# A change to a kernel

A Trainium2 kernel in raw Bass. Each change is traced through the code before it is run; then its result is given, and at the end why.

## The inputs

From the reference program:

~~~python
kernel_name = 'mk_vit_tower_d1_tok_img512_r4_c966cf'
~~~

The reference program's inputs, by name, type and shape:

~~~text
x: float32 [64, 3, 224, 224]
L0_tok_W: float32 [128, 2352]
L0_tok_b: float32 [128]
L0_tok_class_token: float32 [1, 128]
L0_tok_pos_embed: float32 [65, 128]
L0_attn_Wq: float32 [128, 128]
L0_attn_bq: float32 [128]
L0_attn_Wk: float32 [128, 128]
L0_attn_bk: float32 [128]
L0_attn_Wv: float32 [128, 128]
L0_attn_bv: float32 [128]
L0_attn_Wo: float32 [128, 128]
L0_attn_bo: float32 [128]
L0_ffn_ln_scale: float32 [128]
L0_ffn_ln_bias: float32 [128]
L0_ffn_shared_in_w: float32 [512, 128]
L0_ffn_shared_out_w: float32 [128, 256]
L0_ffn_shared_out_b: float32 [128]
L0_ffn_expert_in_w: float32 [512, 128]
L0_ffn_expert_out_weight: float32 [8, 128, 256]
L0_ffn_expert_out_bias: float32 [8, 128]
L0_ffn_group_gate_w: float32 [2, 128]
L0_ffn_expert_gate_w: float32 [8, 128]
L0_ffn_group_bias: float32 [2]
L0_ffn_expert_bias: float32 [8]
~~~

## The kernel

This version passes the check below. Parts that the changes do not touch are left out, as marked.

~~~python
from contextlib import ExitStack
import numpy as np
import concourse.bass as bass
from concourse import mybir
F32 = mybir.dt.float32
F32R = mybir.dt.float32r
ALU = mybir.AluOpType
ACT = mybir.ActivationFunctionType
AX = mybir.AxisListType
IMAGES, CHANNELS, SIDE, GRID = 64, 3, 224, 8
PATCH = SIDE // GRID
NPATCH = GRID * GRID
SEQ = NPATCH + 1
D = 128
IN_D = CHANNELS * PATCH * PATCH
NMAIN = IN_D // 128
NTAIL = IN_D - NMAIN * 128
GROUP_IMAGES = 8
GROUPS = IMAGES // GROUP_IMAGES
TOK = GROUP_IMAGES * NPATCH
TILES = TOK // 128
# ... lines 22 to 25 left out
EXPERTS, EG = 8, 4
# ... lines 27 to 37 left out
C_ID, C_PAR, C_TRI, C_THR, C_HROW, C_HMASK, C_PMASK = 0, 128, 130, 146, 150, 158, 286
# ... lines 39 to 59 left out
        self.sem = ctx.enter_context(nc.semaphore(name))
        self.per = per
def need(engine, event, g, k=None):
    value = event.per * g + (event.per if k is None else k)
    if isinstance(value, int) and value <= 0:
        return
    engine.wait_ge(event.sem, value)
def vit_tower(nc, A, out):
    ctx = ExitStack()
    with ctx:
# ... lines 70 to 73 left out
        def ev(name, per=1):
            return Event(ctx, nc, name, per)
# ... lines 76 to 93 left out
        ident = const[:, C_ID:C_ID + 128]
        pos_t = const[:, V_POS:V_POS + NPATCH]
        tok_b, bk_col, bv_col, ln_scale, ln_bias = (const[:, v:v + 1] for v in (V_TOK_B, V_BK, V_BV, V_SCALE, V_BIAS))
        x_main = sb("x_main", [128, NMAIN, TOK])
# ... lines 98 to 141 left out
        e_logit = sb("e_logit", [128, TILES * 2, EG])
        g_sel = sb("g_sel", [128, TILES, 2])
        e_max = sb("e_max", [128, TILES * 2])
        e_shift = sb("e_shift", [128, TILES * 2, EG])
        e_exp = sb("e_exp", [128, TILES * 2, EG])
        e_ge = sb("e_ge", [128, TILES * 2, EG * EG])
        e_row = sb("e_row", [128, TILES * 2, EG])
        e_col = sb("e_col", [128, TILES * 2, EG])
        e_top = sb("e_top", [128, TILES * 2, EG])
        count = sb("count", [128, TILES, BIAS_ROWS])
        e_keep = sb("e_keep", [128, TILES, EXPERTS])
        e_group = sb("e_group", [128, TILES, EXPERTS])
        e_den = sb("e_den", [128, 4, TILES])
        comb = sb("comb", [128, TILES, EXPERTS])
# ... lines 156 to 160 left out
        prod = [sb(f"prod{i}", [128, 2, EG * D]) for i in range(3)]
# ... lines 162 to 167 left out
        w_in_raw, w_eout_raw = silu, prod
# ... lines 169 to 184 left out
        tc_soft = [sb("tc_soft", [128, 2, NPATCH]), x_main[:, 8, 0:2 * NPATCH].rearrange("p (a m) -> p a m", m=NPATCH)]
        tc_val = x_main[:, 8, 256:256 + EARLY * HEADS]
# ... lines 187 to 189 left out
        tc_pcc = sb("tc_pcc", [128, 4])
        tc_pcc_bd = sb("tc_pcc_bd", [128, 2, 16, 2])
        tc_prob_t = sb("tc_prob_t", [128, 256])
# ... lines 193 to 199 stand in the diff
        h2_cls, z_cls, zc_t = x_main[:, 9, 0:D], x_main[:, 9, D:2 * D], x_main[:, 9, 2 * D:2 * D + IMAGES]
        silu_cls = x_main[:, 16, 0:HC * IMAGES].rearrange("p (c n) -> p c n", n=IMAGES)
        hidden_cls = x_main[:, 17, 0:HC * IMAGES].rearrange("p (c n) -> p c n", n=IMAGES)
        comb_cls = x_main[:, 16, 256:256 + EXPERTS].rearrange("p (t e) -> p t e", e=EXPERTS)
        zc_hi = sb("zc_hi", [128, IMAGES], F32R)
# ... lines 205 to 209 left out
        B0 = ps("B0", [128, 512])
        B1 = ps("B1", [128, 512])
        O = ps("O", [128, 512])
        C = ps("C", [128, 2, 512])
# ... lines 214 to 219 left out
        stored = ev("stored", 32)
# ... lines 221 to 245 left out
        route_step, comb_done, count_done = ev("route_step", 17), ev("comb_done"), ev("count_done", 2)
# ... lines 247 to 250 left out
        sh_full, ysh_done = ev("sh_full"), ev("ysh_done")
        e_full, prod_done = ev("e_full", 2 * TILES), ev("prod_done", 2 * TILES)
        tree1_done, tree2_done, tree_done = ev("tree1_done", TILES), ev("tree2_done", TILES), ev("tree_done", TILES)
        yout_done = ev("yout_done")
        table_done = ev("table_done", 2)
        pool_init = ev("pool_init", 0)
        hcls_step, cpow_step = ev("hcls_step", 0), ev("cpow_step", 0)
        cpe, cact, cdve = ev("cpe", 0), ev("cact", 0), ev("cdve", 0)
# ... lines 259 to 266 stand in the diff
                     (bq_row[:, :], A["bq_row"].to_broadcast([128, D]))]
        ffn_loads = [(w_in_raw[0][:, :], A["w_in"][:, 0]), (w_in_raw[1][:, :], A["w_in"][:, 1]),
                     (w_eout_raw[0][:, :, :], A["w_eout"][:, 0].rearrange("p (a e) d -> p a (e d)", e=EG)),
                     (w_eout_raw[1][:, :, :], A["w_eout"][:, 1].rearrange("p (a e) d -> p a (e d)", e=EG)),
# ... lines 271 to 285 left out
        def prob_bank(p):
            return (B0, B1)[p % 2]
        def is_class(g):
            return isinstance(g, int) and g == GROUPS
        def ffn_banks(g, k):
# ... lines 291 to 293 left out
            if g == GROUPS - 1:
                return (B0, B1) if k % 2 == 0 else (acc, O)
# ... lines 296 to 304 left out
        def comb_of(g):
            return comb_cls if is_class(g) else comb
        def class_score_bank(half):
            return (O, acc)[half][:, 128:256]
        def is_int(g, value):
            return isinstance(g, int) and g == value
        def z_bank(g):
            return C0 if is_int(g, 0) else B1
        def gate_bank(g):
            return B1[:, 64:128] if is_class(g) else O[:, 384:512] if g == GROUPS - 1 else C1
        def count_bank(g):
            return B0[:, 128:256] if is_class(g) else B1 if g == GROUPS - 1 else B0
        def shared_bank(g):
            return B0[:, 384:512] if is_class(g) else B0 if g == GROUPS - 1 else C0
        def shared_t_bank(g):
            return B0[:, 256:384] if is_class(g) else B0 if g == GROUPS - 1 else C0
        ysh_t = hn_t
        def expert_bank(u):
            return (C1, scores[:, 0, :], scores[:, 1, :], C0)[u % 4]
        block = ctx.enter_context(nc.Block())
        @block.sync
        def _(sp):
# ... lines 327 to 330 left out
            def load_piece(g, i, a, b):
                    need(sp, x_used, g - 1, i + 1)
                    src = A["x_main"][bass.ds(g, 1), :, a:b, :].rearrange("g p j t -> (g p) j t")
                    sp.dma_start(x_main[:, a:b, :], src).then_inc(x_in[i].sem, 16)
            def load_tail(g):
                need(sp, xtlo_done, g - 1)
                src = A["x_tail"][bass.ds(g, 1), :, :].rearrange("g p t -> (g p) t")
                sp.dma_start(x_tail[:, :], src).then_inc(x_in[-1].sem, 16)
            def store(g):
                need(sp, yout_done, g)
                for b2 in range(2):
                    sp.dma_start(out_rows(g, b2), y_out[64 * b2:64 * b2 + 64, :].rearrange("n (t d) -> n t d", d=D))\
                        .then_inc(stored.sem, 16)
# ... lines 344 to 347 left out
            for dst, src in ffn_loads:
                sp.dma_start(dst, src).then_inc(w_ffn.sem, 16)
# ... lines 350 to 353 left out
            with sp.Fori(5, GROUPS) as g:
                store(g - 5)
# ... lines 356 to 363 stand in the diff
                                 y_end[64 * b2:64 * b2 + 64, t0 * D:t1 * D].rearrange("n (t d) -> n t d", d=D))\
                        .then_inc(stored.sem, 16)
            need(sp, yout_done, GROUPS - 1)
# ... lines 367 to 372 stand in the diff
            mm = nc.tensor.matmul
            def transposes(dst, tiles, rows=128):
                for t, src in enumerate(tiles):
                    last = nc.tensor.transpose(dst[0:rows, t * 128:(t + 1) * 128], src, ident)
                return last
            def patch(g, j0, j1):
                if j0 == 0:
                    need(pe, hT_done, g - 1)
                for j in range(j0, j1):
# ... lines 382 to 386 left out
                    if j < NMAIN:
                        last = mm(acc[:, :], w_patch[:, j, :], x_main[:, j, :], start=(j == 0), stop=False)
                        if any(j == b - 1 for _, b in PIECES):
                            last.then_inc(x_used.sem, 1)
                    else:
                        need(pe, xtlo_done, g)
                        mm(acc[:, :], w_tail[:, :], x_tail_hi[:, :], start=False, stop=False)
                        mm(acc[:, :], w_tail[:, :], x_tail_lo[:, :], start=False, stop=True)\
# ... lines 395 to 403 left out
            def k_proj(g):
                need(pe, hnt_done, g)
                if not is_int(g, 1):
                    need(pe, zt_done, g - 1)
                mm(B1[:, :], wk[:, :], hn_t[:, :], start=True, stop=True).then_inc(k_full.sem, 1)
            def q_proj(g):
                need(pe, h2_done, g - 1)
                for t in range(TILES):
                    last = mm(B0[:, t * D:(t + 1) * D], hn_t[:, t * 128:(t + 1) * 128], wq[:, :], start=True, stop=True)
                last.then_inc(q_full.sem, 1)
            def k_sums(g):
                need(pe, kt_done, g)
                need(pe, o1_done, g - 1)
                for t in range(TILES):
                    last = mm(O[:, t * 16:(t + 1) * 16], k_t[:, t * 128:(t + 1) * 128], k_sel[:, :], start=True, stop=True)
                last.then_inc(ks_full.sem, 1)
            def v_proj(g):
                need(pe, qraw_done, g)
                for t in range(TILES):
                    last = mm(B0[:, t * D:(t + 1) * D], hn_t[:, t * 128:(t + 1) * 128], wv[:, :], start=True, stop=True)
# ... lines 424 to 535 left out
            def shared_t(g, n, parts=(0, 1)):
# ... lines 537 to 546 left out
                if 1 in parts:
                    need(pe, cnt_done, g)
                    mm(dst, w_sout[:, 1, :], hidden_of(g)[:, 1, 0:n], start=False, stop=False)
                    mm(dst, bias_s[:, :], count_t[:, 0:n], start=False, stop=True).then_inc(sht_full.sem, 1)
# ... lines 551 to 556 left out
            def expert(g, u, rows):
                t, half = u // 2, u % 2
                if u == 0:
                    need(pe, hlo_done, g)
                if is_class(g):
                    need(pe, hid_done, g)
                elif u >= 4:
                    need(pe, prod_done, g, u - 3)
                elif g == GROUPS - 1:
                    need(pe, prod_done, g - 1, u + 5)
                elif u == 0:
                    need(pe, sub_done, g + 1)
                    if g < GROUPS - 2:
                        need(pe, nat_done, g + 2)
                elif u == 3:
                    need(pe, ysh_done, g)
                dst = (acc, O)[u] if is_class(g) else expert_bank(u)
                cols = slice(t * 128, t * 128 + rows)
                side_hi, side_lo = hidden_sides(g)
                for c in range(HC):
                    w_hi, w_lo = (w[:, c, half * EG:(half + 1) * EG, :].rearrange("p e d -> p (e d)")
                                  for w in (w_eout_hi, w_eout_lo))
                    h_hi, h_lo = side_hi[:, c, cols], side_lo[:, c, cols]
                    mm(dst[0:rows, :], h_hi, w_hi, start=(c == 0), stop=False)
                    mm(dst[0:rows, :], h_hi, w_lo, start=False, stop=False)
                    last = mm(dst[0:rows, :], h_lo, w_hi, start=False, stop=(c == HC - 1))
                last.then_inc((ecls_full if is_class(g) else e_full).sem, 1)
            def class_columns():
                pe.wait_ge(cdve.sem, 9)
                nc.tensor.transpose(C0[:, 0:128], k_cls[:, :], ident)
                nc.tensor.transpose(C0[:, 128:256], qn_cls[:, :], ident).then_inc(cpe.sem, 1)
            def class_scores(half):
# ... lines 589 to 592 left out
                nc.tensor.transpose(class_score_bank(half), cls_scores[:, half * 128:(half + 1) * 128], ident)\
                    .then_inc(tsc_full.sem, 1)
            def class_probs(half):
                pe.wait_ge(tsum_step.sem, 6 * half + 6)
                need(pe, hT_done, GROUPS - 1)
                nc.tensor.transpose(acc[:, 256 + half * 128:256 + (half + 1) * 128],
                                    tc_soft[half].rearrange("p a m -> p (a m)"), ident).then_inc(tpr_full.sem, 1)
            def class_values(first, end):
# ... lines 601 to 605 left out
                for pair in range(first, end):
                    for b2, bank, col in ((0, acc, pair * HEADS), (1, O, pair * HEADS + (128 if pair < EARLY else 0))):
                        r = slice(64 * b2, 64 * b2 + 64)
                        last = mm(bank[:, col:col + HEADS], v_bd[r, pair, b2, :, :].rearrange("p h c -> p (h c)"),
# ... lines 610 to 612 left out
                elif end == IMAGES // 2:
                    pe.wait_ge(cdve.sem, 20)
                    mm(O[:, 256:256 + IMAGES], v_cls_rows[:, :], tc_pcc_bd[:, :, :, :].rearrange("p a b c -> p (a b c)"),
                       start=True, stop=True).then_inc(tval_full.sem, 1)
            def class_out():
# ... lines 618 to 623 stand in the diff
                nc.tensor.transpose(B1[:, 0:IMAGES], z_cls[0:IMAGES, :], ident[0:IMAGES, 0:IMAGES]).then_inc(zt_full.sem, 1)
            patch(0, 0, NMAIN)
            pe.wait_ge(wt_done.sem, 2)
# ... lines 627 to 631 left out
            nc.tensor.transpose(B1[:, 0:128], hn_cls[:, :], ident).then_inc(cpe.sem, 1)
            patch(1, 3, 4)
            pe.wait_ge(cact.sem, 1)
            mm(O[:, 0:128], hn_cls_t[:, :], wq[:, :], start=True, stop=True)
            mm(O[:, 128:256], hn_cls_t[:, :], wk[:, :], start=True, stop=True)
            mm(O[:, 256:384], hn_cls_t[:, :], wv[:, :], start=True, stop=True)
            mm(O[:, 384:512], bv_col[:, 0:1].to_broadcast([128, 128]), wo[:, :], start=True, stop=True)\
# ... lines 639 to 798 left out
            expert(L - 1, 0, 128)
# ... lines 800 to 803 left out
            expert(L - 1, 1, 128)
            class_values(EARLY, 17)
            expert(L - 1, 2, 128)
            class_values(17, 23)
            z_transpose(L)
            expert(L - 1, 3, 128)
            class_values(23, IMAGES // 2)
            ffn_in(L, 0, TOK)
            expert(L - 1, 4, 128)
            gates(L, TILES, 128)
            expert(L - 1, 5, 128)
            ffn_in(L, 1, TOK)
            expert(L - 1, 6, 128)
            ffn_in(L, 2, TOK)
            expert(L - 1, 7, 128)
# ... lines 819 to 823 left out
            expert(L, 0, 128)
            class_z_transpose()
            expert(L, 1, 128)
# ... lines 827 to 829 left out
            shared_natural(L, TILES, 128)
            expert(L, 2, 128)
            ffn_in(GROUPS, 2, IMAGES)
# ... lines 833 to 846 stand in the diff
                return nc.scalar.activation(dst, src, func, **kw)
            def load_table(g, k, func):
                need(act, table_done, g, k)
                go(table_row[:, :], const[:, 0:1], func).then_inc(table_done.sem, 1)
            def natural(g, par):
                need(act, nat_full, g)
                need(act, h2_done, g - 2)
                go(h_nat[par][:, :], C1[:, :]).then_inc(nat_done.sem, 1)
            def normed_t(g):
                need(act, hnt_full, g)
                go(hn_t[:, :], B1[:, :]).then_inc(hnt_done.sem, 1)
            def k_plain(g):
                need(act, k_full, g)
                go(k_t[:, :], B1[:, :], ACT.Relu, bias=bk_col[:, 0:1]).then_inc(kt_done.sem, 1)
            def q_masked(g):
                need(act, qt_full, g)
                for e in range(2):
                    go(q_mask[:, :, e, :], B1[:, :].rearrange("p (b n) -> p b n", n=NPATCH),
                       scale=const[:, C_PAR + e:C_PAR + e + 1]).then_inc(q_done.sem, 1)
            def v_blocks(g):
                need(act, v_full, g)
                for b2 in range(2):
                    r = slice(64 * b2, 64 * b2 + 64)
                    go(v_bd[r, bass.ds(g * TILES, TILES), b2, :, :], B0[r, :].rearrange("p (a h c) -> p a h c", h=HP, c=32))\
                        .then_inc(v_done.sem, 1)
            def k_blocks(g):
                need(act, k_full, g)
                for hp in range(HP):
                    r = slice(32 * hp, 32 * hp + 32)
                    go(k_bd[r, :, hp, 0:NPATCH], B1[r, :].rearrange("p (b m) -> p b m", m=NPATCH), ACT.Relu,
                       bias=bk_col[r, 0:1])\
                        .then_inc(kbd_done.sem, 1)
            def exps(g, p):
# ... lines 880 to 883 left out
                go(probs[p % 2][:, :, :].rearrange("p h (b m) -> p h b m", b=2),
                   shift[p % 2][:, :, :, 0:NPATCH], ACT.Exp).then_inc(exp_done.sem, 1)
                go(exp_cls[:, p], shift[p % 2][:, :, :, NPATCH], ACT.Exp)\
                    .then_inc(exp_done.sem, 1)
            def tail_high(g):
                need(act, x_in[-1], g)
                need(act, acc_full, g - 1)
                go(x_tail_hi[:, :], x_tail[:, :]).then_inc(xthi_done.sem, 1)
            def probs_out(g, p):
# ... lines 893 to 895 left out
                go(probs_t[p % 2][:, :], prob_bank(p)[:, :]).then_inc(pt_done.sem, 1)
            def attn_out(g):
                need(act, ot_full, g)
                go(attn_t[:, :], B1[:, :]).then_inc(ot_done.sem, 1)
            def z_out(g, n):
# ... lines 901 to 904 left out
                for dst in (hi, plain):
                    go(dst[:, 0:n], z_bank(g)[:, 0:n], ACT.Identity, scale=ln_scale[:, 0:1], bias=ln_bias[:, 0:1])\
                        .then_inc(zt_done.sem, 1)
            def hidden_high(g, c, n):
                need(act, hid_done, g, HC + c + 1)
                if g == GROUPS - 1:
                    need(act, e_full, g - 1)
                go(hidden_sides(g)[0][:, c, 0:n], silu_of(g, c)[:, 0:n]).then_inc(hhi_done.sem, 1)
            def route_exp(g, tiles, rows):
                need(act, shift_done, g)
                go(e_exp[0:rows, 0:2 * tiles, :], e_shift[0:rows, 0:2 * tiles, :], ACT.Exp).then_inc(rexp_done.sem, 1)
            def silus(g, k, n):
# ... lines 917 to 921 left out
                go(silu_of(g, k % 2)[:, 0:n], ffn_banks(g, k)[0][:, 0:n], ACT.Silu).then_inc(silu_done.sem, 1)
            def counts_out(g, n):
                need(act, cnt_full, g)
                go(count_t[:, 0:n], count_bank(g)[0:BIAS_ROWS, 0:n]).then_inc(cnt_done.sem, 1)
            def shared_out(g, n):
                need(act, sht_full, g)
# ... lines 928 to 933 stand in the diff
                act.dma_start(dst, src).then_inc(w_first.sem, 16)
            for dst, src in row_loads:
# ... lines 936 to 939 left out
            go(hn_cls_t[:, :], B1[:, 0:128]).then_inc(cact.sem, 1)
            normed_t(0)
            tail_high(1)
            def weights_high():
                act.wait_ge(w_ffn.sem, FFN)
                for i in range(2):
                    go(w_in_hi[:, i], w_in_raw[i][:, :]).then_inc(whi_done.sem, 1)
                for c in range(HC):
                    go(w_eout_hi[:, c].rearrange("p e d -> p (e d)"), w_eout_raw[c].rearrange("p a b -> p (a b)"))\
                        .then_inc(whi_done.sem, 1)
                go(bias_hi[:, :], out_bias[:, :]).then_inc(whi_done.sem, 1)
                go(bias_own[:, 0, :], out_bias[:, :], scale=const[0:BIAS_ROWS, C_BIAS + 1:C_BIAS + 2]).then_inc(whi_done.sem, 1)
            def class_columns():
                act.wait_ge(cpe.sem, 3)
                go(k_cls_t[:, :], C0[:, 0:1]).then_inc(cact.sem, 1)
                go(qn_cls_t[:, :], C0[:, 128:129]).then_inc(cact.sem, 1)
                act.wait_ge(cact.sem, 3)
                for hp in range(HP):
                    r = slice(32 * hp, 32 * hp + 32)
                    go(k_bd[r, :, hp, NPATCH:SEQ], k_cls_t[r, 0:1].unsqueeze(2).to_broadcast([32, GROUP_IMAGES, 1]))\
                        .then_inc(cact.sem, 1)
            def class_exps(half):
                act.wait_ge(tmax_step.sem, 4 * half + 4)
                pair = slice(2 * half, 2 * half + 2)
                go(tc_soft[half][:, :, :], tc_soft[half][:, :, :], ACT.Exp).then_inc(texp_done.sem, 1)
                go(tc_cc_exp[:, pair], tc_cc[:, pair], ACT.Exp).then_inc(texp_done.sem, 1)
            def class_probs_out(half):
                act.wait_ge(tpr_full.sem, half + 1)
                go(tc_prob_t[:, half * 128:(half + 1) * 128], acc[:, 256 + half * 128:256 + (half + 1) * 128])\
                    .then_inc(tpr_done.sem, 1)
            def class_values_out():
                act.wait_ge(tval_full.sem, 1)
                go(tc_val[:, :], O[:, 128:128 + EARLY * HEADS]).then_inc(tval_done.sem, 1)
# ... lines 973 to 1069 left out
            hidden_high(GROUPS, 0, IMAGES)
            hidden_high(GROUPS, 1, IMAGES)
            load_table(L, 5, ACT.Exp)
# ... lines 1073 to 1078 stand in the diff
            def bcast(ap, n):
                return ap.unsqueeze(len(ap.shape)).to_broadcast(list(ap.shape) + [n])
            def moments(src, stats, m, var, scale, offset, bn_done, step, var_done, g, tiles, rows):
                r, T = slice(0, rows), slice(0, tiles)
# ... lines 1083 to 1089 left out
                v.tensor_scalar(m[r, 0, T], m[r, 1, T], 0.5, None, ALU.mult).then_inc(step.sem, 1)
                v.scalar_tensor_tensor(m[r, 4, T], m[r, 2, T], D / 4.0, m[r, 2, T], ALU.mult, ALU.mult)\
# ... lines 1092 to 1095 left out
                v.tensor_scalar(var[r, T], m[r, 5, T], scale / D, offset, ALU.mult, ALU.add).then_inc(var_done.sem, 1)
            def normalise(dst, src, mv, rstd, done, tiles, rows):
                for t in range(tiles):
                    v.tensor_scalar(dst[0:rows, t * 128:(t + 1) * 128], src[0:rows, t * 128:(t + 1) * 128],
                                    mv[0:rows, 0, t:t + 1], rstd[0:rows, t:t + 1], ALU.subtract, ALU.mult)\
                        .then_inc(done.sem, 1)
            def tokens(g, par):
                need(dve, acc_full, g)
                v.scalar_tensor_tensor(h_t[par][:, :].rearrange("p (b n) -> p b n", n=NPATCH),
                                       acc[:, :].rearrange("p (b n) -> p b n", n=NPATCH), tok_b[:, 0:1],
                                       pos_t[:, :].unsqueeze(1).to_broadcast([128, GROUP_IMAGES, NPATCH]),
                                       ALU.add, ALU.mult).then_inc(hT_done.sem, 1)
# ... lines 1108 to 1113 left out
            def q_add(g):
                need(dve, q_full, g)
                need(dve, qt_full, g - 1)
                v.tensor_tensor(q_nat[:, :].rearrange("p (t d) -> p t d", d=D),
                                B0[:, :].rearrange("p (t d) -> p t d", d=D),
                                bq_row[:, :].unsqueeze(1).to_broadcast([128, TILES, D]), ALU.add)\
                    .then_inc(qraw_done.sem, 1)
            def q_norm(g):
# ... lines 1122 to 1130 left out
                v.scalar_tensor_tensor(q_nat[:, :].rearrange("p (h d) -> p h d", d=DH),
                                       q_nat[:, :].rearrange("p (h d) -> p h d", d=DH), 0.0,
                                       bcast(q_rec[:, :, :].rearrange("p t h -> p (t h)"), DH), ALU.max, ALU.mult)\
# ... lines 1134 to 1178 left out
            def residual(g, par):
                need(dve, y_full, g)
                need(dve, hbo_done, g)
                v.tensor_tensor(h2[par][:, :], B0[:, :], h_nat[par][:, :], ALU.add).then_inc(h2_done.sem, 1)
# ... lines 1183 to 1215 left out
            def choose_top(g, tiles, rows):
# ... lines 1217 to 1235 left out
                for first in (0, EXPERTS + 1):
                    cnt = count[r, 0:T, first:first + EXPERTS].rearrange("p t (a e) -> p t a e", e=EG)
                    v.tensor_tensor(cnt, e_row[r, 0:S].rearrange("p (t a) e -> p t a e", a=2), bcast(g_sel[r, 0:T], EG),
                                    ALU.mult).then_inc(count_done.sem, 1)
            def weights(g, tiles, rows):
# ... lines 1241 to 1246 left out
                r, T, S = slice(0, rows), tiles, 2 * tiles
# ... lines 1248 to 1250 left out
                chained(v.tensor_tensor(e_keep[r, 0:T], ex, count[r, 0:T, 0:EXPERTS], ALU.mult))
                chained(v.tensor_tensor(e_group[r, 0:T].rearrange("p t (a e) -> p t a e", e=EG),
                                        e_exp[r, 0:S].rearrange("p (t a) e -> p t a e", a=2), bcast(g_sel[r, 0:T], EG),
                                        ALU.mult))
                chained(v.tensor_reduce(e_den[r, 0, 0:T], e_keep[r, 0:T], AX.X, ALU.add))
                chained(v.tensor_reduce(e_den[r, 1, 0:T], e_group[r, 0:T], AX.X, ALU.add))
                chained(v.scalar_tensor_tensor(e_den[r, 2, 0:T], e_den[r, 1, 0:T], 1e-8, e_den[r, 0, 0:T],
                                               ALU.mult, ALU.add))
                chained(v.reciprocal(e_den[r, 3, 0:T], e_den[r, 2, 0:T]))
                v.tensor_tensor(comb_of(g)[r, 0:T], e_keep[r, 0:T], bcast(e_den[r, 3, 0:T], EXPERTS), ALU.mult)\
                    .then_inc(comb_done.sem, 1)
                assert n == route_step.per, n
            def hidden_mul(g, k, n):
# ... lines 1264 to 1267 left out
                v.tensor_tensor(dst[:, 0:n], silu_of(g, c)[:, 0:n], ffn_banks(g, k)[1][:, 0:n], ALU.mult)\
                    .then_inc(hid_done.sem, 1)
            def shared_add(g, src, tiles, rows):
                need(dve, sh_full, g)
                if g < GROUPS - 1:
                    need(dve, stored, g - 1)
                dst = y_cls if is_class(g) else y_end if g == GROUPS - 1 else y_out
                v.tensor_tensor(dst[0:rows, 0:tiles * D], shared_bank(g)[0:rows, 0:tiles * D],
                                src[0:rows, 0:tiles * D], ALU.add).then_inc(ysh_done.sem, 1)
            def weigh(g, u, rows):
                t, half = u // 2, u % 2
                need(dve, e_full, g, u + 1)
                if u == 0:
                    need(dve, comb_done, g)
                if half == 0:
                    if t == 3:
                        need(dve, tree_done, g, 1)
                    else:
                        need(dve, tree_done, g - 1, (4, 2, 3)[t])
                src = expert_bank(u)
                v.tensor_tensor(prod[t % 3][0:rows, half, :].rearrange("p (e d) -> p e d", d=D),
                                src[0:rows, :].rearrange("p (e d) -> p e d", d=D),
                                bcast(comb[0:rows, t, half * EG:(half + 1) * EG], D), ALU.mult).then_inc(prod_done.sem, 1)
            def output(g, tiles, rows):
                need(dve, ysh_done, g)
                need(dve, tree_done, g, tiles)
# ... lines 1294 to 1309 stand in the diff
                for half, bank in ((0, acc), (1, O)):
                    need(dve, ecls_full, 0, half + 1)
                    v.tensor_tensor(prod_cls[r, half, :].rearrange("p (e d) -> p e d", d=D),
                                    bank[r, :].rearrange("p (e d) -> p e d", d=D),
                                    bcast(comb_cls[r, 0, half * EG:(half + 1) * EG], D), ALU.mult)\
# ... lines 1315 to 1322 stand in the diff
            dve.wait_ge(wt_done.sem, 1)
            low = slice(64, TAIL_ROWS)
            v.tensor_tensor(w_tail[low, :], w_patch_tail[low, :], w_tail[low, :].bitcast(F32), ALU.subtract)\
# ... lines 1326 to 1328 left out
            v.tensor_tensor(h_cls[:, :], cls_row[:, :], pos0_row[:, :], ALU.mult).then_inc(hcls_step.sem, 1)
# ... lines 1330 to 1336 left out
            v.tensor_scalar(hn_cls[:, :], h_cls[:, :], cls_mv[:, 0:1], cls_rstd[:, 0:1], ALU.subtract, ALU.mult)\
# ... lines 1338 to 1354 left out
            v.tensor_tensor(qn_cls[:, :].rearrange("p (h d) -> p h d", d=DH),
                            q_cls[:, :].rearrange("p (h d) -> p h d", d=DH), bcast(k_cls_sum[:, 16:24], DH),
                            ALU.mult).then_inc(cdve.sem, 1)
            v.tensor_copy(v_cls[:, :], O[:, 256:384]).then_inc(cdve.sem, 1)
            v.tensor_tensor(bo2[:, :], O[:, 384:512], bo_row[:, :], ALU.add).then_inc(cdve.sem, 1)
            def class_rows():
                dve.wait_ge(cdve.sem, 11)
                for e in range(2):
                    r = slice(64 * e, 64 * e + 64)
                    v.tensor_copy(v_cls_hp[r], v_cls[r].rearrange("p (h e d) -> p h e d", e=2, d=DH)[:, :, e, :])\
                        .then_inc(cdve.sem, 1)
                v.tensor_tensor(cc_mul[:, :], qn_cls[:, :], k_cls[:, :], ALU.mult).then_inc(cdve.sem, 1)
                v.tensor_tensor(v_cls_rows[:, :], v_cls[:, :], const[:, C_HMASK:C_HMASK + 128], ALU.mult)\
# ... lines 1368 to 1373 left out
                v.tensor_tensor(cc_pick[:, :], cc_row[:, :], const[:, C_HROW:C_HROW + 8], ALU.mult)\
# ... lines 1375 to 1389 left out
            def class_softmax(half):
# ... lines 1391 to 1398 left out
                v.tensor_tensor(tc_pcc[:, pair], tc_cc_exp[:, pair], tc_sum[:, 2, pair], ALU.mult).then_inc(tsum_step.sem, 1)
# ... lines 1400 to 1402 left out
                v.tensor_tensor(tc_pcc_bd[:, half], tc_pcc[:, pair].unsqueeze(1).to_broadcast([128, 16, 2]),
                                bcast(const[:, C_PMASK:C_PMASK + 16], 2), ALU.mult).then_inc(tsum_step.sem, 1)
            def class_own():
# ... lines 1406 to 1408 left out
                for b2, src, a, b in ((0, acc[:, 0:256], 0, IMAGES // 2), (1, tc_val, 0, EARLY),
                                      (1, O[:, first:256], EARLY, IMAGES // 2)):
                    v.tensor_tensor(tc_own[:, b2, a:b], src.rearrange("p (a h) -> p a h", h=HEADS),
                                    const[:, C_HEAD:C_HEAD + HEADS].unsqueeze(1).to_broadcast([128, b - a, HEADS]),
                                    ALU.mult).then_inc(town_step.sem, 1)
# ... lines 1414 to 1446 left out
            def body(g, par):
# ... lines 1448 to 1451 left out
                if not last:
                    dve.wait_ge(cact.sem, 3)
                    v.tensor_scalar(k_sel[:, HEADS:16], const[:, C_HEAD:C_HEAD + HEADS], qn_cls_t[:, 0:1], None,
                                    ALU.mult).then_inc(cdve.sem, 1)
# ... lines 1456 to 1516 left out
            output(L - 2, TILES, 128)
# ... lines 1518 to 1523 left out
            weigh(L - 1, 0, 128)
            weigh(L - 1, 1, 128)
            weigh(L - 1, 2, 128)
            weigh(L - 1, 3, 128)
# ... lines 1528 to 1531 left out
            weigh(L - 1, 4, 128)
            choose_top(L, TILES, 128)
            hidden_mul(L, 1, TOK)
            weigh(L - 1, 5, 128)
            hidden_mul(L, 2, TOK)
            weigh(L - 1, 6, 128)
# ... lines 1538 to 1541 left out
            weigh(L - 1, 7, 128)
            weights(L, TILES, 128)
            weigh(L, 0, 128)
            hidden_mul(GROUPS, 0, IMAGES)
            hidden_mul(GROUPS, 1, IMAGES)
            shared_add(L, h2[1], TILES, 128)
            logits(GROUPS, 1, IMAGES)
# ... lines 1549 to 1569 stand in the diff
            def norm_scale1(g):
                need(pool, var1_done, g)
                q.tensor_tensor(rstd1[:, :], var1[:, :], neg_half[:, :], ALU.pow).then_inc(rstd1_done.sem, 1)
# ... lines 1573 to 1582 left out
            def class_value(g, half):
                need(pool, rec_done, g, half + 1)
                need(pool, attn_done, g - 1, 4 * half + 4)
                pair = slice(2 * half, 2 * half + 2)
                q.tensor_tensor(p_cls[half][:, :, :, :], exp_cls[:, pair],
                                row_rec[:, pair], ALU.mult).then_inc(pcls_done.sem, 1)
                need(pool, pcls_done, g, half + 1)
                for a in range(2):
                    q.tensor_tensor(attn_cls[half][:, a],
                                    p_cls[half][:, a].unsqueeze(3).to_broadcast([128, HP, 2, DH]),
                                    v_cls_hp[:, :, :].unsqueeze(2).to_broadcast([128, HP, 2, DH]), ALU.mult)\
                        .then_inc(acls_done.sem, 1)
            def weights_low():
# ... lines 1596 to 1606 left out
                q.tensor_scalar(bias_own[:, 1, :], bias_hi[:, :].bitcast(F32), const[0:BIAS_ROWS, C_BIAS:C_BIAS + 1], None,
                                ALU.mult).then_inc(wlo_done.sem, 1)
# ... lines 1609 to 1617 left out
            def hidden_low(g, c, n):
                need(pool, hhi_done, g, c + 1)
                hi, lo = hidden_sides(g)
# ... lines 1621 to 1627 stand in the diff
                q.tensor_tensor(p[r, 0, 0:2 * D], p[r, 0, 0:2 * D], p[r, 0, 2 * D:4 * D], ALU.add)\
                    .then_inc(tree2_done.sem, 1)
                need(pool, tree2_done, g, t + 1)
# ... lines 1631 to 1646 stand in the diff
                q.tensor_tensor(x_tail_lo[:, :], x_tail[:, :], x_tail_hi[:, :].bitcast(F32), ALU.subtract)\
                    .then_inc(xtlo_done.sem, 1)
            q.memset(neg_half[:, :], -0.5).then_inc(pool_init.sem, 1)
# ... lines 1650 to 1706 left out
            z_low(GROUPS, IMAGES)
            expert_sum(L - 1, 3, 128)
            hidden_low(GROUPS, 0, IMAGES)
# ... lines 1710 to 1716 stand in the diff
           L0_attn_bk, L0_attn_Wv, L0_attn_bv, L0_attn_Wo, L0_attn_bo, L0_ffn_ln_scale, L0_ffn_ln_bias,
           L0_ffn_shared_in_w, L0_ffn_shared_out_w, L0_ffn_shared_out_b, L0_ffn_expert_in_w,
           L0_ffn_expert_out_weight, L0_ffn_expert_out_bias, L0_ffn_group_gate_w, L0_ffn_expert_gate_w,
# ... lines 1720 to 1735 left out
    layouts = {
        "x_main": xg[:, :main].reshape(GROUPS, NMAIN, 128, TOK).transpose(0, 2, 1, 3),
# ... lines 1738 to 1747 left out
        "w_eout": np.asarray(L0_ffn_expert_out_weight).transpose(2, 0, 1).reshape(HC, 128, EXPERTS, D)
# ... lines 1749 to 1763 left out
~~~

## The check

Each version is built for the chip and then run in the instruction-level simulator with its race detector on. The run must end, and the outputs must be finite and agree with the reference within bounds. A version can fail by a data race, a semaphore race, a deadlock, NaN or inf, wrong values, a read of memory that it has not written, or a refusal by the build. The simulator fills memory that was never written with NaN and refuses most reads of bytes that still belong to an earlier tile. The race detector takes semaphore waits and drains, with what follows from them, as order. Queue order serves between TensorE's matmuls and transposes, except in the row-tile case below; on another engine it does not order a compute instruction's write after an earlier compute instruction's read, whatever the distance. It also counts as data races, when nothing orders them, two engines on one PSUM bank and 32-partition quadrant, reads included; two matmuls from different row tiles of one tiling mode into one bank and quadrant; and two Pool instructions in which different Q7 cores both read or both write the same 16 partitions, the cores being counted from each operand's start partition. A wait on an engine's compute instruction covers its earlier compute instructions. Most reads of SBUF or PSUM bytes last written under another tensor's name are refused, padding included.

## Change 1, to the kernel above

~~~diff
--- before.py
+++ after.py
@@ -193,7 +193,7 @@
         tc_own = x_main[:, 11, :].rearrange("p (b a h) -> p b a h", b=2, h=HEADS)
         tc_own_sum = sb("tc_own_sum", [128, 2, IMAGES // 2])
         table_row = sb("table_row", [128, 1])
-        y_cls, routed_cls = x_main[:, 12, 0:D], x_main[:, 12, D:2 * D]
+        y_cls = x_main[:, 12, 0:D]
         tc_attn_t = x_main[:, 13, 0:IMAGES]
         prod_cls = x_main[:, 14:16, :]
         y_end = x_main[:, 7, :]
@@ -259,8 +259,8 @@
         tsc_full, tmax_step, texp_done, tsum_step = ev("tsc_full"), ev("tmax_step", 4), ev("texp_done", 2), ev("tsum_step", 6)
         tpr_full, tpr_done, tval_full, tval_done = ev("tpr_full"), ev("tpr_done"), ev("tval_full"), ev("tval_done")
         town_step, tout_full = ev("town_step", 5), ev("tout_full")
-        ecls_full, prodcls_done, treecls_step = ev("ecls_full", 2), ev("prodcls_done", 2), ev("treecls_step", 3)
-        end_step, ycls_done = ev("end_step", 3), ev("ycls_done")
+        ecls_full, prodcls_done, clssum_full = ev("ecls_full", 2), ev("prodcls_done", 2), ev("clssum_full")
+        end_step, ycls_done, act_weighed = ev("end_step", 6), ev("ycls_done"), ev("act_weighed", EG)
         POOL_INIT = 4
         first_loads = [(w_patch_tail[:, :], A["w_patch_tail"]), (const[:, :], A["const"])]
         row_loads = [(hidden[:, 0, :], A["rows"].to_broadcast([128, 4 * D])), (w_attn[:, :, :], A["w_attn"]),
@@ -356,8 +356,6 @@
                 load_x(g)
             for g in range(GROUPS - 5, GROUPS - 1):
                 store(g)
-            sp.wait_ge(ycls_done.sem, 1)
-            sp.dma_start(out[:, 0, :], y_cls[0:IMAGES, 0:D]).then_inc(stored.sem, 16)
             def store_end(t0, t1):
                 for b2 in range(2):
                     sp.dma_start(out_rows(GROUPS - 1, b2)[:, t0:t1, :],
@@ -367,6 +365,8 @@
             store_end(0, TILES - 1)
             need(sp, yout_done, GROUPS)
             store_end(TILES - 1, TILES)
+            sp.wait_ge(ycls_done.sem, 1)
+            sp.dma_start(out[:, 0, :], y_cls[0:IMAGES, 0:D]).then_inc(stored.sem, 16)
             sp.wait_ge(stored.sem, 32 * GROUPS + 32 + 16)
         @block.tensor
         def _(pe):
@@ -618,6 +618,14 @@
                 pe.wait_ge(town_step.sem, 5)
                 need(pe, hid_done, GROUPS - 1, 3)
                 mm(B0[0:IMAGES, 0:D], tc_attn_t[:, :], wo[:, :], start=True, stop=True).then_inc(tout_full.sem, 1)
+            def class_sum():
+                pe.wait_ge(prodcls_done.sem, 2)
+                need(pe, ysh_done, GROUPS)
+                for e in range(EXPERTS):
+                    last = mm(B0[0:IMAGES, 0:D], ident[0:IMAGES, 0:IMAGES],
+                              prod_cls[0:IMAGES, e // EG, (e % EG) * D:(e % EG + 1) * D],
+                              start=(e == 0), stop=(e == EXPERTS - 1))
+                last.then_inc(clssum_full.sem, 1)
             def class_z_transpose():
                 need(pe, z_done, GROUPS, 1)
                 need(pe, cnt_done, GROUPS - 1)
@@ -833,14 +841,15 @@
             ffn_in(GROUPS, 3, IMAGES)
             expert(L, 3, 128)
             counts(GROUPS, 1, IMAGES)
+            expert(L, 4, 128)
+            expert(L, 5, 128)
             shared_t(GROUPS, IMAGES)
-            expert(L, 4, 128)
             expert(GROUPS, 0, IMAGES)
             expert(GROUPS, 1, IMAGES)
             shared_natural(GROUPS, 1, IMAGES)
-            expert(L, 5, 128)
             expert(L, 6, 128)
             expert(L, 7, 128)
+            class_sum()
         @block.scalar
         def _(act):
             def go(dst, src, func=ACT.Copy, **kw):
@@ -928,6 +937,13 @@
                 if is_class(g):
                     need(act, sh_full, g - 1)
                 go(ysh_t[:, 0:n], shared_t_bank(g)[:, 0:n]).then_inc(sht_done.sem, 1)
+            def weigh_third():
+                need(act, comb_done, GROUPS - 1)
+                need(act, tree_done, GROUPS - 2, 3)
+                need(act, e_full, GROUPS - 1, 6)
+                for e in range(EG):
+                    go(prod[2][:, 1, e * D:(e + 1) * D], expert_bank(5)[:, e * D:(e + 1) * D],
+                       scale=comb[:, 2, EG + e:EG + e + 1]).then_inc(act_weighed.sem, 1)
             for i, (a, b) in enumerate(PIECES):
                 act.dma_start(w_patch[:, a:b, :], A["w_patch"][:, a:b, :]).then_inc(w_piece[i].sem, 16)
             for dst, src in first_loads:
@@ -1073,6 +1089,7 @@
             route_exp(GROUPS, 1, IMAGES)
             counts_out(GROUPS, IMAGES)
             shared_out(GROUPS, IMAGES)
+            weigh_third()
         @block.vector
         def _(dve):
             v = nc.vector
@@ -1294,16 +1311,23 @@
                 y = y_end if g == GROUPS - 1 else y_out
                 v.tensor_tensor(y[0:rows, 0:tiles * D], y[0:rows, 0:tiles * D],
                                 routed[0:rows, 0:tiles].rearrange("p t d -> p (t d)"), ALU.add).then_inc(yout_done.sem, 1)
-            def last_tile(half):
-                p, y, done = prod[(TILES - 1) % 3], y_end[:, (TILES - 1) * D:], (end_step, yout_done)[half]
-                need(dve, prod_done, GROUPS - 1, 2 * TILES - 1 + half)
-                v.tensor_tensor(p[:, half, 0:2 * D], p[:, half, 0:2 * D], p[:, half, 2 * D:4 * D], ALU.add)\
+            def last_tile_sum():
+                p, y = prod[(TILES - 1) % 3], y_end[:, (TILES - 1) * D:]
+                need(dve, prod_done, GROUPS - 1, 2 * TILES - 2)
+                v.tensor_tensor(p[:, 0, 0:2 * D], p[:, 0, 0:2 * D], p[:, 0, 2 * D:4 * D], ALU.add)\
                     .then_inc(end_step.sem, 1)
-                need(dve, end_step, half, 1)
-                v.tensor_tensor(p[:, half, 0:D], p[:, half, 0:D], p[:, half, D:2 * D], ALU.add).then_inc(end_step.sem, 1)
-                need(dve, end_step, half, 2)
+                dve.wait_ge(end_step.sem, 1)
+                v.tensor_tensor(p[:, 0, 0:D], p[:, 0, 0:D], p[:, 0, D:2 * D], ALU.add).then_inc(end_step.sem, 1)
+                dve.wait_ge(end_step.sem, 2)
                 need(dve, ysh_done, GROUPS - 1)
-                v.tensor_tensor(y, y, p[:, half, 0:D], ALU.add).then_inc(done.sem, 1)
+                v.tensor_tensor(y, y, p[:, 0, 0:D], ALU.add).then_inc(end_step.sem, 1)
+            def last_tile_end():
+                y = y_end[:, (TILES - 1) * D:]
+                need(dve, e_full, GROUPS - 1, 8)
+                for e in range(EG):
+                    dve.wait_ge(end_step.sem, 3 + e)
+                    v.scalar_tensor_tensor(y, expert_bank(7)[:, e * D:(e + 1) * D], comb[:, 3, EG + e:EG + e + 1], y,
+                                           ALU.mult, ALU.add).then_inc((end_step if e < EG - 1 else yout_done).sem, 1)
             def class_weigh():
                 need(dve, comb_done, GROUPS)
                 r = slice(0, IMAGES)
@@ -1315,8 +1339,8 @@
                         .then_inc(prodcls_done.sem, 1)
             def class_output():
                 need(dve, ysh_done, GROUPS)
-                dve.wait_ge(treecls_step.sem, 3)
-                v.tensor_tensor(y_cls[0:IMAGES, :], y_cls[0:IMAGES, :], routed_cls[0:IMAGES, :], ALU.add)\
+                need(dve, clssum_full, 0)
+                v.tensor_tensor(y_cls[0:IMAGES, :], y_cls[0:IMAGES, :], B0[0:IMAGES, 0:D], ALU.add)\
                     .then_inc(ycls_done.sem, 1)
             dve.wait_ge(w_first.sem, FIRST)
             v.tensor_copy(w_tail[:, :], w_patch_tail[:, :]).then_inc(wt_done.sem, 1)
@@ -1549,21 +1573,19 @@
             choose(GROUPS, 1, IMAGES)
             hidden_mul(GROUPS, 2, IMAGES)
             hidden_mul(GROUPS, 3, IMAGES)
-            output(L - 1, TILES, 128)
             weigh(L, 1, 128)
             weigh(L, 2, 128)
             weigh(L, 3, 128)
+            output(L - 1, TILES, 128)
+            weigh(L, 4, 128)
             weights(GROUPS, 1, IMAGES)
-            weigh(L, 4, 128)
             class_weigh()
-            weigh(L, 5, 128)
             shared_add(GROUPS, h2_cls, 1, IMAGES)
+            weigh(L, 6, 128)
+            last_tile_sum()
+            output(L, TILES - 1, 128)
+            last_tile_end()
             class_output()
-            output(L, TILES - 1, 128)
-            weigh(L, 6, 128)
-            last_tile(0)
-            weigh(L, 7, 128)
-            last_tile(1)
         @block.gpsimd
         def _(pool):
             q = nc.gpsimd
@@ -1621,7 +1643,11 @@
                 q.tensor_tensor(lo[:, c, 0:n], silu_of(g, c)[:, 0:n], hi[:, c, 0:n].bitcast(F32), ALU.subtract)\
                     .then_inc(hlo_done.sem, 1)
             def expert_sum(g, t, rows):
-                need(pool, prod_done, g, 2 * t + 2)
+                if is_int(g, GROUPS - 1) and t == 2:
+                    need(pool, prod_done, g, 5)
+                    need(pool, act_weighed, 0)
+                else:
+                    need(pool, prod_done, g, 2 * t + 2)
                 r, p = slice(0, rows), prod[t % 3]
                 q.tensor_tensor(p[r, 0, :], p[r, 0, :], p[r, 1, :], ALU.add).then_inc(tree1_done.sem, 1)
                 need(pool, tree1_done, g, t + 1)
@@ -1631,16 +1657,6 @@
                 if t == 0:
                     need(pool, yout_done, g - 1)
                 q.tensor_tensor(routed[r, t, :], p[r, 0, 0:D], p[r, 0, D:2 * D], ALU.add).then_inc(tree_done.sem, 1)
-            def class_sum():
-                pool.wait_ge(prodcls_done.sem, 2)
-                r = slice(0, IMAGES)
-                q.tensor_tensor(prod_cls[r, 0, :], prod_cls[r, 0, :], prod_cls[r, 1, :], ALU.add).then_inc(treecls_step.sem, 1)
-                pool.wait_ge(treecls_step.sem, 1)
-                q.tensor_tensor(prod_cls[r, 0, 0:2 * D], prod_cls[r, 0, 0:2 * D], prod_cls[r, 0, 2 * D:4 * D], ALU.add)\
-                    .then_inc(treecls_step.sem, 1)
-                pool.wait_ge(treecls_step.sem, 2)
-                q.tensor_tensor(routed_cls[r, :], prod_cls[r, 0, 0:D], prod_cls[r, 0, D:2 * D], ALU.add)\
-                    .then_inc(treecls_step.sem, 1)
             def tail_low(g):
                 need(pool, xthi_done, g)
                 need(pool, acc_full, g - 1)
@@ -1710,7 +1726,6 @@
             hidden_low(GROUPS, 1, IMAGES)
             expert_sum(L, 0, 128)
             expert_sum(L, 1, 128)
-            class_sum()
             expert_sum(L, 2, 128)
 OUT_SHAPE = (IMAGES, SEQ, D)
 def kernel(x, L0_tok_W, L0_tok_b, L0_tok_class_token, L0_tok_pos_embed, L0_attn_Wq, L0_attn_bq, L0_attn_Wk,
~~~

### Trace

1. The diff in order.
- `routed_cls` goes; `y_cls` stays at `x_main[:, 12, 0:D]`.
- Events: `treecls_step` out; `clssum_full` (per 1) and `act_weighed` (per 4) in; `end_step` per 6.
- SP: the `y_cls` store moves behind both `store_end` calls.
- PE: new `class_sum()`, 8 matmuls into `B0[0:64, 0:128]`. `expert(L, 4)` and `expert(L, 5)` move ahead of `shared_t(GROUPS)`.
- Act: `weigh_third()` does unit 5, from `expert_bank(5)` to `prod[2][:, 1]`.
- DVE: `last_tile` is split into `last_tile_sum` and `last_tile_end`; `class_output` reads B0; the tail is reordered, with units 5 and 7 no longer weighed.
- Pool: `expert_sum` for t=2 of the last group has new waits; `class_sum` is removed.

2. Counts on `prod_done` (per 8, base 56 for L = 7). DVE now issues units 0, 1, 2, 3, 4, 6, giving 57 to 62. `expert(L, u)` for u = 4, 5, 6, 7 waits 57, 58, 59, 60, that is units 0 to 3, the last readers of C1, scores 0, scores 1 and C0. `expert_sum(L, 0)` waits 58 and `expert_sum(L, 1)` waits 60. `expert_sum(L, 2)` waits 61, unit 4. `last_tile_sum` waits `2 * TILES - 2` = 6, so 62, unit 6. No printed wait asks for 63 or 64. Each number names the intended unit.

3. Does `weigh_third` read finished data? `need(act, e_full, GROUPS - 1, 6)` is 62: unit 5 is the sixth expert of the group on PE, and PE still issues 4, 5, 6, 7 in order. `expert_bank(5)` is `scores[:, 0, :]`. The comb wait is `comb_done` 8, from `weights(L)`. `weights(GROUPS)` writes `comb_cls` in `x_main`, so `comb` stays unchanged. Afterwards PE writes only B0, acc, O, scores 1 and C0 in the printed tail, so nothing collides with Act on scores 0.

4. Does Act overwrite products still in use? `prod[2]` was last read by `expert_sum(L - 1, 2)`. The wait is `tree_done` 4·6+3 = 27, which is exactly that sum. DVE's unit 4 writes `prod[2][:, 0]` and Act writes `prod[2][:, 1]`: disjoint bytes. Pool then reads both after `prod_done` 61 and `act_weighed` 4, and four increments are given. The scale columns `comb[:, 2, 4+e]` are right for half 1 of tile 2. A Copy with a column scale is the form `q_masked` uses, and ScalarE may read PSUM. Closed.

5. `last_tile_sum`: `prod[3 % 3]` is `prod[0]`. Unit 6 entered it after `tree_done` of L, 1. Operation one folds columns 256:512 into 0:256 and brings `end_step` to 1; operation two waits 1 and gives 2; operation three waits 2 and `ysh_done` 8, adds to `y_end[:, 384:512]`, and gives 3.

6. `last_tile_end`: `e_full` 64 covers unit 7 in C0. e=0 waits 3 and gives 4; e=1 waits 4 and gives 5; e=2 waits 5 and gives 6; e=3 waits 6 and raises `yout_done`. Each in-place accumulation into `y` follows its predecessor's completion. The arithmetic is bank times `comb[:, 3, 4+e]` plus `y`; one tensor input is in PSUM, which the Trainium skill's PSUM page permits. Could this `yout_done` increment satisfy SP's wait for 8 before `output(L, TILES - 1)` has completed? The e=3 operation waits for `end_step` 6, raised by an instruction behind `output`; a wait covers the engine's earlier ones. SP sees 8 for tiles 0 to 2 and 9 for tile 3.

7. `class_sum` operands: `ident[0:64, 0:64]` transposed is identity, K=64, M=64, and the right side is `prod_cls[0:64, e // 4, ...]` of 128 columns. e=0 takes columns 0:128 of row 0; e=5 takes 128:256 of row 1; e=7 takes 384:512 of row 1. `start` only at e=0, `stop` at e=7: one group of eight terms. `ident` serves as an operand for other PE work, and `x_main` is created with the same unspecified dtype. `class_weigh` writes the 64 rows and `prodcls_done` 2 covers both halves.

8. Is anyone else on B0? `need(pe, ysh_done, GROUPS)` is 9: the class `shared_add` has read `B0[:, 384:512]`. It needed `sh_full` from `shared_natural`, issued after the class `shared_t`, which needs `cnt_done`. Act's `shared_out` read B0; `shared_natural` takes `ysh_t` as its input, though its wait is in an omitted line. DVE's earlier B0 reads precede `shared_add`. All eight matmuls start at partition 0, so one row tile. `first_mm` clears bits over B0's first two quadrants, but no accumulation remains open there. `class_output` reads after `clssum_full` 1, and PE issues nothing later.

9. Moved PE work: `expert(L, 4)` and `expert(L, 5)` before `shared_t(GROUPS)`. Can this close a cycle? They need `weigh(L, 0)` and `weigh(L, 1)`. Ahead of `weigh(L, 1)` DVE has `choose(GROUPS)` and `hidden_mul(GROUPS, 2)` and `(GROUPS, 3)`, whose PE inputs are issued before expert 4. No dependence on `shared_t(GROUPS)` is visible.

10. DVE's late `output(L - 1)`: it needs `tree_done` 28, which Pool gives through `expert_sum(L - 1, 3)`. Pool's `expert_sum(L, 0)` needs `yout_done` 7 before overwriting `routed`. `weigh(L, 1)` to `weigh(L, 3)` need only tree steps of L - 1. `weigh(L, 6)`, which needs `tree_done` 29, follows `output(L - 1)`. No cycle there.

11. The remaining tail: `class_weigh` needs experts of GROUPS 0 and 1, whose PE predecessors need Act's `counts_out` and DVE's hidden products, all earlier. `shared_add(GROUPS)` needs Act's `shared_out`, ahead of `weigh_third`. `weigh(L, 6)` needs expert 6, which needs unit 2. `output(L, 3)` needs Pool t=2, which needs Act's four; Act needs only `e_full` 62. Expert 7 needs unit 3. `class_sum` needs `class_weigh` and `shared_add`, both issued before DVE blocks on C0. Everything drains.

12. SP total: seven stores of 32, two end stores of 32, and 16 give 304; the final wait is 256 + 32 + 16 = 304. The last mid-run `stored` wait, in `shared_add(6)`, asks 192, met by stores 0 to 5 alone; store 6 needs a later `yout_done`.

13. Removed names: with Pool's `class_sum` go its `prodcls_done` wait, now on PE, and `treecls_step`, replaced by `clssum_full`. One extra semaphore net is slight.

14. Weighing: no fault was followed to a failure. The riskiest access is `class_sum` writing B0 behind other engines' reads, closed by `need(pe, ysh_done, GROUPS)`; next is Act's write into `prod[2][:, 1]`, closed by `need(act, tree_done, GROUPS - 2, 3)`. Hidden lines leave a small doubt. The forecast is a pass.

Verdict before the run: it passes the check (chance of passing: 89 in 100).

### Result

The version passed the check. It also gave the right result on a Trainium2 chip.

## Why change 1 passed

A near version failed with a data race:

~~~text
PsumBankConflict: PSUM bank conflict (core 0): DVE READ(C) and the earlier Activation READ(C) both use PSUM bank 6, partitions 0-31, and nothing orders them: the earlier instruction is Activation instruction #357 and engine DVE is only synchronized with Activation instructions through #355.
Prior Instruction I-3298 : ACT Activation out=[dt.float32@x_main_set+6784:[[9216, 128], [1, 128]]] in=[dt.float32@C_set+384:[[1024, 128], [1, 128]], 0, dt.float32@comb_set+31:[[32, 128], [1, 1]], 0] func=ActivationFunctionType.Copy  update:S[act_weighed]++1
[cut]
~~~

From that version to this one (the hunks that bear on the fault; 2 others are left out):

~~~diff
--- before.py
+++ after.py
@@ -946,9 +945,4 @@
                     go(prod[2][:, 1, e * D:(e + 1) * D], expert_bank(5)[:, e * D:(e + 1) * D],
                        scale=comb[:, 2, EG + e:EG + e + 1]).then_inc(act_weighed.sem, 1)
-            def weigh_last():
-                need(act, e_full, GROUPS - 1, 8)
-                for e in range(2):
-                    go(weighed[:, e * D:(e + 1) * D], expert_bank(7)[:, (2 + e) * D:(3 + e) * D],
-                       scale=comb[:, 3, EG + 2 + e:EG + 3 + e]).then_inc(act_weighed.sem, 1)
             for i, (a, b) in enumerate(PIECES):
                 act.dma_start(w_patch[:, a:b, :], A["w_patch"][:, a:b, :]).then_inc(w_piece[i].sem, 16)
@@ -1097,5 +1091,4 @@
             shared_out(GROUPS, IMAGES)
             weigh_third()
-            weigh_last()
         @block.vector
         def _(dve):
@@ -1332,14 +1325,8 @@
                 y = y_end[:, (TILES - 1) * D:]
                 need(dve, e_full, GROUPS - 1, 8)
-                for e in range(2):
+                for e in range(EG):
                     dve.wait_ge(end_step.sem, 3 + e)
                     v.scalar_tensor_tensor(y, expert_bank(7)[:, e * D:(e + 1) * D], comb[:, 3, EG + e:EG + e + 1], y,
-                                           ALU.mult, ALU.add).then_inc(end_step.sem, 1)
-                need(dve, act_weighed, 0, EG + 1)
-                dve.wait_ge(end_step.sem, 5)
-                v.tensor_tensor(y, y, weighed[:, 0:D], ALU.add).then_inc(end_step.sem, 1)
-                need(dve, act_weighed, 0, EG + 2)
-                dve.wait_ge(end_step.sem, 6)
-                v.tensor_tensor(y, y, weighed[:, D:2 * D], ALU.add).then_inc(yout_done.sem, 1)
+                                           ALU.mult, ALU.add).then_inc((end_step if e < EG - 1 else yout_done).sem, 1)
             def class_weigh():
                 need(dve, comb_done, GROUPS)
@@ -1659,5 +1646,5 @@
                 if is_int(g, GROUPS - 1) and t == 2:
                     need(pool, prod_done, g, 5)
-                    need(pool, act_weighed, 0, EG)
+                    need(pool, act_weighed, 0)
                 else:
                     need(pool, prod_done, g, 2 * t + 2)
~~~

The easiest break is a PSUM bank shared by Activation and DVE. The checker counts two engines' reads of one bank and quadrant as a conflict, and the Trainium skill's PSUM page (PSUM bank collisions) agrees, disjoint columns included.

In the near version `weigh_last` let Activation read columns 256:512 of `expert_bank(7)`, C0, while DVE's `last_tile_end` read columns 0:256. Both waited for `need(..., e_full, GROUPS - 1, 8)`; DVE's `end_step` waits name only its own instructions, so neither engine's reads of C0 waited for the other's. I-3298 reads `C_set+384` with `comb_set+31`, so it is the e=1 call. The DVE instruction is not named; likely it is a `scalar_tensor_tensor` of `last_tile_end`. DVE was synchronized through #355, likely the last `weigh_third` call: `output(L, TILES - 1, 128)` waits on Pool, whose t=2 sum waits for four `act_weighed` increments. #357 lies beyond that.

Here `for e in range(EG):` keeps all four reads of unit 7 on DVE. Activation's remaining PSUM work of this kind is unit 5, in `scores[:, 0, :]`. DVE's last read of that bank is unit 1. `expert(L, 5)` waits `prod_done` 58, which covers it, and `weigh_third` waits `e_full` 62. DVE's later reads in the tail are of other banks: scores 1, C1, C0, acc, O and B0.

The trace in hindsight. The forecast was right. Steps 2, 3 and 6 decided it: 58 and 62 order unit 5, and all of unit 7 stays on DVE. The trace never asked whether Activation and DVE could read one bank together, so it closed the near version's risk only by its counts.

False: step 10, "need only tree steps of L - 1": units 1 to 3 also wait `e_full` 58, 59 and 60, and only unit 2 has a tree wait. Step 11, "Act needs only `e_full` 62": it also waits `comb_done` 8 and `tree_done` 27. Neither changes the outcome.

Steps 8 and 9 rested partly on left-out lines, such as the waits of `shared_natural`; the clean simulator run settles that doubt for the checker, and the chip run gave the right result.

To carry over. When part of an evacuation moves to another engine, check that each PSUM bank and quadrant has one reading engine at a time, or a wait between them; disjoint columns of the bank do not help.
